# First full version of a chunked RWKV-style block: five engines with hand-placed semaphores, a three-stage software pipeline over eight chunks of eight sequences, and a scan-based recurrence

A Trainium2 kernel in raw Bass, reviewed for correctness before it was run.

## The reference

~~~python
import numpy as np
import jax
import jax.numpy as jnp
def _softmax(x, axis=-1):
    return jax.nn.softmax(x, axis=axis)
def _gelu(x):
    return jax.nn.gelu(x, approximate=True)
def _silu(x):
    return jax.nn.silu(x)
def _sigmoid(x):
    return jax.nn.sigmoid(x)
def _layernorm(x, axis=-1, eps=1e-05):
    m = jnp.mean(x, axis=axis, keepdims=True)
    v = jnp.var(x, axis=axis, keepdims=True)
    return (x - m) / jnp.sqrt(v + eps)
def _scatter_add(tgt, idx, src, axis=0):
    return tgt.at[idx].add(src)
def _segment_sum(src, seg, n):
    return jax.ops.segment_sum(src, seg, n)
kernel_name = 'mk_xattn_seq_d1_seqx_r8_1d617c'
def setup_inputs(seed: int=0):
    np.random.seed(seed)
    _w = jnp.asarray
    def _rec_inputs():
        import jax
        import jax.numpy as jnp
        _rk = jax.random.key(seed)
        x = -0.0002928 + 1 * jax.random.normal(jax.random.fold_in(_rk, 1), (64, 64, 256), jnp.float32)
        _lenS = 64 - jax.random.randint(jax.random.fold_in(_rk, 7), (64,), 0, max(1, 64 // 4) + 1, jnp.int32)
        _lenS2 = 64 - jax.random.randint(jax.random.fold_in(_rk, 8), (64,), 0, max(1, 64 // 4) + 1, jnp.int32)
        _ctx_2048P = jax.random.normal(jax.random.fold_in(_rk, 11), (64, 16, 256), jnp.float32)
        _ctx_2048c = jax.random.dirichlet(jax.random.fold_in(_rk, 511), 0.3 * jnp.ones((16,), jnp.float32), (64, 64))
        _ctx_2048t = jnp.einsum('bsk,bkd->bsd', _ctx_2048c, _ctx_2048P)
        _ctx_2048t = _ctx_2048t * jax.lax.rsqrt(jnp.mean(jnp.square(_ctx_2048t)) + 1e-12) * 0.953939
        ctx_2048 = 0.000189249 + 0.0999589 * (_ctx_2048t + 0.3 * jax.random.normal(jax.random.fold_in(_rk, 611), (64, 64, 256), jnp.float32))
        return (x, ctx_2048)
    x, ctx_2048 = _rec_inputs()
    def _L0_xattn_setup():
        import jax, jax.numpy as jnp
        import numpy as np
        B, L, E, H = (4, 64, 256, 32)
        S = E // H
        EXTRA_MAA, EXTRA_DECAY = (32, 64)
        EPS = 1e-05
        def _ln(x, w, b):
            m = jnp.mean(x, axis=-1, keepdims=True)
            v = jnp.mean((x - m) ** 2, axis=-1, keepdims=True)
            return (x - m) * jax.lax.rsqrt(v + EPS) * w + b
        def _token_shift(xn, prev_row):
            first = (prev_row - xn[:, 0])[:, None]
            rest = xn[:, :-1] - xn[:, 1:]
            return jnp.concatenate([first, rest], axis=1)
        key = jax.random.key(seed)
        ks = jax.random.split(key, 24)
        rn = lambda k, shp, s=1.0: jax.random.normal(k, shp, dtype=jnp.float32) * s
        return dict(x=rn(ks[0], (B, L, E)), state=rn(ks[1], (B, 2 + S, E), 0.1), ln1_w=jnp.ones((E,), jnp.float32), ln1_b=jnp.zeros((E,), jnp.float32), ln2_w=jnp.ones((E,), jnp.float32), ln2_b=jnp.zeros((E,), jnp.float32), maa_x=rn(ks[2], (E,), 0.02), maa_w1=rn(ks[3], (E, 5 * EXTRA_MAA), 0.02), maa_w2=rn(ks[4], (5, EXTRA_MAA, E), 0.02), maa_stack=rn(ks[5], (5, E), 0.02), time_decay=rn(ks[6], (E,), 0.5), decay_w1=rn(ks[7], (E, EXTRA_DECAY), 0.02), decay_w2=rn(ks[8], (EXTRA_DECAY, E), 0.02), faaaa=rn(ks[9], (H, S), 0.1), Wr=rn(ks[10], (E, E), 0.02), Wk=rn(ks[11], (E, E), 0.02), Wv=rn(ks[12], (E, E), 0.02), Wg=rn(ks[13], (E, E), 0.02), Wo=rn(ks[14], (E, E), 0.02), gn_w=jnp.ones((E,), jnp.float32), gn_b=jnp.zeros((E,), jnp.float32), ffn_maa_k=rn(ks[15], (E,), 0.02), ffn_maa_r=rn(ks[16], (E,), 0.02), ffn_Wk=rn(ks[17], (E, E), 0.02), ffn_Wr=rn(ks[18], (E, E), 0.02), ffn_Wv=rn(ks[19], (E, E), 0.02), i=0)
    _L0_xattn_all = _L0_xattn_setup()
    _L0_xattn_in = {k: v for k, v in _L0_xattn_all.items() if k in ('ln1_w', 'ln1_b', 'ln2_w', 'ln2_b', 'maa_x', 'maa_w1', 'maa_w2', 'maa_stack', 'time_decay', 'decay_w1', 'decay_w2', 'faaaa', 'Wr', 'Wk', 'Wv', 'Wg', 'Wo', 'gn_w', 'gn_b', 'ffn_maa_k', 'ffn_maa_r', 'ffn_Wk', 'ffn_Wr', 'ffn_Wv')}
    del _L0_xattn_all
    return {'x': x, 'ctx_2048': ctx_2048, 'L0_xattn_ln1_w': _L0_xattn_in['ln1_w'], 'L0_xattn_ln1_b': _L0_xattn_in['ln1_b'], 'L0_xattn_ln2_w': _L0_xattn_in['ln2_w'], 'L0_xattn_ln2_b': _L0_xattn_in['ln2_b'], 'L0_xattn_maa_x': _L0_xattn_in['maa_x'], 'L0_xattn_maa_w1': _L0_xattn_in['maa_w1'], 'L0_xattn_maa_w2': _L0_xattn_in['maa_w2'], 'L0_xattn_maa_stack': _L0_xattn_in['maa_stack'], 'L0_xattn_time_decay': _L0_xattn_in['time_decay'], 'L0_xattn_decay_w1': _L0_xattn_in['decay_w1'], 'L0_xattn_decay_w2': _L0_xattn_in['decay_w2'], 'L0_xattn_faaaa': _L0_xattn_in['faaaa'], 'L0_xattn_Wr': _L0_xattn_in['Wr'], 'L0_xattn_Wk': _L0_xattn_in['Wk'], 'L0_xattn_Wv': _L0_xattn_in['Wv'], 'L0_xattn_Wg': _L0_xattn_in['Wg'], 'L0_xattn_Wo': _L0_xattn_in['Wo'], 'L0_xattn_gn_w': _L0_xattn_in['gn_w'], 'L0_xattn_gn_b': _L0_xattn_in['gn_b'], 'L0_xattn_ffn_maa_k': _L0_xattn_in['ffn_maa_k'], 'L0_xattn_ffn_maa_r': _L0_xattn_in['ffn_maa_r'], 'L0_xattn_ffn_Wk': _L0_xattn_in['ffn_Wk'], 'L0_xattn_ffn_Wr': _L0_xattn_in['ffn_Wr'], 'L0_xattn_ffn_Wv': _L0_xattn_in['ffn_Wv']}
def reference(x, ctx_2048, L0_xattn_ln1_w, L0_xattn_ln1_b, L0_xattn_ln2_w, L0_xattn_ln2_b, L0_xattn_maa_x, L0_xattn_maa_w1, L0_xattn_maa_w2, L0_xattn_maa_stack, L0_xattn_time_decay, L0_xattn_decay_w1, L0_xattn_decay_w2, L0_xattn_faaaa, L0_xattn_Wr, L0_xattn_Wk, L0_xattn_Wv, L0_xattn_Wg, L0_xattn_Wo, L0_xattn_gn_w, L0_xattn_gn_b, L0_xattn_ffn_maa_k, L0_xattn_ffn_maa_r, L0_xattn_ffn_Wk, L0_xattn_ffn_Wr, L0_xattn_ffn_Wv):
    import jax
    import jax.numpy as jnp
    def _L0_xattn_ref(x, state, ln1_w, ln1_b, ln2_w, ln2_b, maa_x, maa_w1, maa_w2, maa_stack, time_decay, decay_w1, decay_w2, faaaa, Wr, Wk, Wv, Wg, Wo, gn_w, gn_b, ffn_maa_k, ffn_maa_r, ffn_Wk, ffn_Wr, ffn_Wv, i):
        import jax, jax.numpy as jnp
        import numpy as np
        B, L, E, H = (4, 64, 256, 32)
        S = E // H
        EXTRA_MAA, EXTRA_DECAY = (32, 64)
        EPS = 1e-05
        def _ln(x, w, b):
            m = jnp.mean(x, axis=-1, keepdims=True)
            v = jnp.mean((x - m) ** 2, axis=-1, keepdims=True)
            return (x - m) * jax.lax.rsqrt(v + EPS) * w + b
        def _token_shift(xn, prev_row):
            first = (prev_row - xn[:, 0])[:, None]
            rest = xn[:, :-1] - xn[:, 1:]
            return jnp.concatenate([first, rest], axis=1)
        b, l = (x.shape[0], x.shape[1])
        i0 = (2 + S) * i + 0
        i1 = (2 + S) * i + 1
        xn = _ln(x, ln1_w, ln1_b)
        sx = _token_shift(xn, state[:, i1])
        xxx = jnp.tanh((xn + sx * maa_x) @ maa_w1).reshape(b, l, 5, 1, EXTRA_MAA)
        xxx = jnp.matmul(xxx, maa_w2).reshape(b, l, 5, E)
        x5 = xn[:, :, None] + sx[:, :, None] * (maa_stack + xxx)
        w = jnp.exp(-jnp.exp(time_decay + jnp.tanh(x5[:, :, 1] @ decay_w1) @ decay_w2))
        w = w.reshape(b, l, H, S)
        r = (x5[:, :, 3] @ Wr.T).reshape(b, l, H, S)
        k = (x5[:, :, 0] @ Wk.T).reshape(b, l, H, S)
        v = (x5[:, :, 2] @ Wv.T).reshape(b, l, H, S)
        g = jax.nn.silu(x5[:, :, 4] @ Wg.T)
        s0 = state[:, (2 + S) * i + 2:(2 + S) * (i + 1)].reshape(b, H, S, S)
        u = faaaa[None, :, :, None]
        def step(s, rkvw):
            r_t, k_t, v_t, w_t = rkvw
            a = k_t[:, :, :, None] * v_t[:, :, None, :]
            out = jnp.einsum('bhk,bhkd->bhd', r_t, u * a + s)
            return (a + w_t[:, :, :, None] * s, out)
        xs = tuple((jnp.moveaxis(t, 1, 0) for t in (r, k, v, w)))
        _, outs = jax.lax.scan(step, s0, xs)
        att = jnp.moveaxis(outs, 0, 1).reshape(b, l, E)
        a4 = att.reshape(b, l, H, S)
        m = jnp.mean(a4, axis=-1, keepdims=True)
        var = jnp.mean((a4 - m) ** 2, axis=-1, keepdims=True)
        att = ((a4 - m) * jax.lax.rsqrt(var + EPS)).reshape(b, l, E) * gn_w + gn_b
        x = x + att * g @ Wo.T
        xn2 = _ln(x, ln2_w, ln2_b)
        sx2 = _token_shift(xn2, state[:, i0])
        xk = xn2 + sx2 * ffn_maa_k
        xr = xn2 + sx2 * ffn_maa_r
        rr = jax.nn.sigmoid(xr @ ffn_Wr.T)
        kk = jnp.square(jax.nn.relu(xk @ ffn_Wk.T))
        x = x + rr * (kk @ ffn_Wv.T)
        return x
    x = _L0_xattn_ref(x, ctx_2048, L0_xattn_ln1_w, L0_xattn_ln1_b, L0_xattn_ln2_w, L0_xattn_ln2_b, L0_xattn_maa_x, L0_xattn_maa_w1, L0_xattn_maa_w2, L0_xattn_maa_stack, L0_xattn_time_decay, L0_xattn_decay_w1, L0_xattn_decay_w2, L0_xattn_faaaa, L0_xattn_Wr, L0_xattn_Wk, L0_xattn_Wv, L0_xattn_Wg, L0_xattn_Wo, L0_xattn_gn_w, L0_xattn_gn_b, L0_xattn_ffn_maa_k, L0_xattn_ffn_maa_r, L0_xattn_ffn_Wk, L0_xattn_ffn_Wr, L0_xattn_ffn_Wv, 0)
    return x
_drawn_inputs = setup_inputs
def setup_inputs(seed=0):
    import zlib
    import numpy as np
    out = dict(_drawn_inputs(seed))
    spreads = {'L0_xattn_ln1_w': (1.0, 0.561),
     'L0_xattn_ln1_b': (0.0, 0.562),
     'L0_xattn_ln2_w': (1.0, 0.6),
     'L0_xattn_ln2_b': (0.0, 0.8),
     'L0_xattn_gn_w': (1.0, 0.6),
     'L0_xattn_gn_b': (0.0, 0.8)}
    factors = {'ctx_2048': 6.391,
     'L0_xattn_maa_x': 8.0,
     'L0_xattn_maa_w1': 6.979,
     'L0_xattn_maa_w2': 6.961,
     'L0_xattn_maa_stack': 8.0,
     'L0_xattn_time_decay': 2.778,
     'L0_xattn_decay_w1': 8.0,
     'L0_xattn_decay_w2': 8.0,
     'L0_xattn_faaaa': 5.393,
     'L0_xattn_ffn_maa_k': 8.0,
     'L0_xattn_ffn_maa_r': 8.0,
     'L0_xattn_ffn_Wk': 3.049,
     'L0_xattn_ffn_Wr': 8.0,
     'L0_xattn_ffn_Wv': 2.824}
    for name, (base, spread) in spreads.items():
        noise = np.random.default_rng([zlib.crc32(name.encode()), seed]).standard_normal(out[name].shape)
        drawn = base * np.exp(spread * noise) if base else spread * noise
        out[name] = jnp.asarray(drawn.astype(out[name].dtype))
    for name, factor in factors.items():
        out[name] = (out[name] * factor).astype(out[name].dtype)
    return out
~~~

## The kernel

A first version; none has passed the check yet.

The kernel computes the whole layer in fp32: layer norm, token shift, low-rank mixing, the r/k/v/w/g projections, the recurrence, group norm, the output projection and the gated feed-forward. It takes eight chunks of 512 tokens. Each pipeline step runs the projections of chunk i, the recurrence of chunk i-1 and the tail of chunk i-2. The recurrence is one `tensor_tensor_scan` per value channel over eight concatenated sequences, with a zero decay at each sequence start so that the initial state is picked up there. Values go through a DRAM scratch to be replicated over the key partitions, and several SBUF buffers are shared to fit.

~~~python
from contextlib import ExitStack
import concourse.bass as bass
from concourse import mybir
F32 = mybir.dt.float32
ALU = mybir.AluOpType
ACT = mybir.ActivationFunctionType
B, L, E, H = 64, 64, 256, 32
S = E // H
LORA, DECAY = 32, 64
EPS = 1e-5
P = 128
HF = E // P
NB = 8
T = NB * L
NCH = B // NB
TT = T // P
G4 = P // H
JH = S // G4
NQ = JH * HF
VECS = ["ln1_w", "ln1_b", "ln2_w", "ln2_b", "maa_x", "maa0", "maa1", "maa2", "maa3", "maa4",
        "time_decay", "u", "gn_w", "gn_b", "ffn_k", "ffn_r"]
COL = {name: HF * n for n, name in enumerate(VECS)}
MIX_K, MIX_W, MIX_V, MIX_R, MIX_G = range(5)
MIXES = [MIX_V, MIX_K, MIX_W, MIX_R, MIX_G]
LARGE = ["Wr", "Wk", "Wv", "Wg", "Wo", "Fk", "Fr", "Fv"]
def build(nc, x, prev, s0, vecs, w1, w2, dw1, dw2, large, consts, out):
    vscr = nc.dram_tensor("v_scratch", [2, H, S, T], F32, kind="Internal").ap()
    with ExitStack() as ctx:
        def sb(name, shape):
            return ctx.enter_context(nc.sbuf_tensor(name, shape, F32))
        def sem(name):
            return ctx.enter_context(nc.semaphore(name))
        prev_sb = sb("prev_sb", [P, 2, HF, B])
        s0_sb = sb("s0_sb", [P, HF, S, B])
        vec_sb = sb("vec_sb", [P, HF * len(VECS)])
        w1_sb = sb("w1_sb", [P, HF, 2 * P])
        w2_sb = sb("w2_sb", [P, 5, E])
        dw1_sb = sb("dw1_sb", [P, HF, P])
        dw2_sb = sb("dw2_sb", [P, E])
        large_sb = sb("large_sb", [P, len(LARGE), HF, E])
        const_sb = sb("const_sb", [P, 2 * P + HF * P + HF * H])
        gn_half = sb("gn_half", [P, 2 * HF])
        eps_sb = sb("eps_sb", [P, 1])
        neg_half = sb("neg_half", [P, TT])
        ident = const_sb[:, 0:P]
        head_mean = const_sb[:, P:2 * P]
        sum_k_wide = const_sb[:, 2 * P:2 * P + HF * P].rearrange("p (a m) -> p a m", a=HF)
        sum_k = const_sb[:, 2 * P + HF * P:].rearrange("p (a m) -> p a m", a=HF)
        x_tok = sb("x_tok", [P, 2, TT, E])
        st1 = sb("st1", [P, TT, 6])
        mv1 = sb("mv1", [P, TT, 2])
        rs1 = sb("rs1", [P, TT])
        xhat = sb("xhat", [P, TT, E])
        xnp = sb("xnp", [P, HF * NB, L + 1])
        sx = sb("sx", [P, HF, T])
        mix = sb("mix", [P, HF, T])
        th = sb("th", [P, 2, T])
        x5 = sb("x5", [P, 2, HF, T])
        v_sb = sb("v_sb", [P, JH, T])
        k_sb = sb("k_sb", [P, 2, HF, T])
        r_sb = sb("r_sb", [P, 2, HF, T])
        w_sb = sb("w_sb", [P, 2, HF, NB, L])
        thd = sb("thd", [P, T])
        rk = sb("rk", [P, HF, T])
        sg = sb("sg", [P, 2, JH, T])
        bonus = sb("bonus", [P, 2, JH, T])
        vrep = sb("vrep", [P, HF, S, T])
        kv = sb("kv", [P, 2, G4, NB, L])
        att = sb("att", [P, JH, T])
        sq = sb("sq", [P, JH, T])
        rstd = sb("rstd", [P, T])
        xres = sb("xres", [P, TT, E])
        st2 = sb("st2", [P, TT, 6])
        mv2 = sb("mv2", [P, TT, 2])
        rs2 = sb("rs2", [P, TT])
        xn2p = sb("xn2p", [P, HF * NB, L + 1])
        xk = sb("xk", [P, HF, T])
        xr = sb("xr", [P, HF, T])
        trr = sb("trr", [P, TT, E])
        ob = sb("ob", [P, TT, E])
        pa = ctx.enter_context(nc.psum_tensor("pa", [P, 2, T], F32))
        pb = ctx.enter_context(nc.psum_tensor("pb", [P, 2, T], F32))
        pc = ctx.enter_context(nc.psum_tensor("pc", [P, 2, T], F32))
        patt = ctx.enter_context(nc.psum_tensor("patt", [P, JH, T], F32))
        pc_tok = pc[:, :, :].rearrange("p a (t e) -> p (a t) e", e=E)
        in_small, in_w, in_large = sem("in_small"), sem("in_w"), sem("in_large")
        x_in = [sem("x_in0"), sem("x_in1")]
        res_in, v_stored, v_in, out_stored = sem("res_in"), sem("v_stored"), sem("v_in"), sem("out_stored")
        inited, halved, prev1_put, prev2_put, s0_put = [sem(n) for n in ("inited", "halved", "prev1_put", "prev2_put", "s0_put")]
        eps1_added, rstd1_ready, eps2_added, rstd2_ready = [sem(n) for n in ("eps1_added", "rstd1_ready", "eps2_added", "rstd2_ready")]
        st1_ready, mv1_ready, xhat_ready, sx_ready, mix_ready = [sem(n) for n in ("st1_ready", "mv1_ready", "xhat_ready", "sx_ready", "mix_ready")]
        mixed, x5_ready, rk_ready, bonus_ready, sg_ready = [sem(n) for n in ("mixed", "x5_ready", "rk_ready", "bonus_ready", "sg_ready")]
        kv_ready, state_ready, rs_ready = [sem(n) for n in ("kv_ready", "state_ready", "rs_ready")]
        att_ready, cen_ready, scaled, y_ready, x2_ready = [sem(n) for n in ("att_ready", "cen_ready", "scaled", "y_ready", "x2_ready")]
        st2_ready, mv2_ready, xhat2_ready, sx2_ready, xk_ready, xr_ready = [sem(n) for n in ("st2_ready", "mv2_ready", "xhat2_ready", "sx2_ready", "xk_ready", "xr_ready")]
        gated, out_ready = sem("gated"), sem("out_ready")
        xn_ready, th_ready, v_ready, k_ready, thd_ready, r_ready = [sem(n) for n in ("xn_ready", "th_ready", "v_ready", "k_ready", "thd_ready", "r_ready")]
        e_ready, w_ready, tg_ready, sq_ready, ln_ready, rstd_ready = [sem(n) for n in ("e_ready", "w_ready", "tg_ready", "sq_ready", "ln_ready", "rstd_ready")]
        xn2_ready, trr_ready, relu_ready, kk_ready = [sem(n) for n in ("xn2_ready", "trr_ready", "relu_ready", "kk_ready")]
        t1_done, w1_done, x_done, pv_done, pk_done, d1_done, pr_done, d2_done, pg_done, cb_done = [
            sem(n) for n in ("t1_done", "w1_done", "x_done", "pv_done", "pk_done", "d1_done", "pr_done", "d2_done", "pg_done", "cb_done")]
        summed, mean_done, var_done, wo_done, t2_done, rr_done, kk_done, y2_done = [
            sem(n) for n in ("summed", "mean_done", "var_done", "wo_done", "t2_done", "rr_done", "kk_done", "y2_done")]
        tg = sb("tg", [P, JH, T])
        e_buf, kk_buf, xhat2, sx2 = tg, sq, ob, rk
        def vec(name, half):
            return vec_sb[:, COL[name] + half:COL[name] + half + 1]
        def weight(name, kt):
            return large_sb[:, LARGE.index(name), kt, :]
        def by_seq(ap):
            return ap.rearrange("p (b t) -> p b t", b=NB)
        v_in_half = [v_in, sem("v_in1")]
        def x5_slot(n):
            return n % 2
        block = ctx.enter_context(nc.Block())
        @block.sync
        def _(sp):
            def load_x(c, p):
                if c >= 2:
                    sp.wait_ge(xhat_ready, TT * (c - 1))
                sp.dma_start(x_tok[:, p], x[c * T:(c + 1) * T, :].rearrange("(t p) e -> p t e", p=P)).then_inc(x_in[p], 16)
            def store_v(c, p):
                sp.wait_ge(v_ready, c + 1)
                for j in range(JH):
                    sp.dma_start(vscr[p, :, G4 * j:G4 * (j + 1), :].rearrange("h d t -> d h t"), v_sb[:, j, :]).then_inc(v_stored, 16)
            def load_v(c, p, half):
                if half == 0:
                    sp.wait_ge(v_stored, 16 * JH * (c + 1))
                if c >= 1:
                    sp.wait_ge(kv_ready, NQ * (c - 1) + (NQ - 1 if half == 0 else NQ))
                heads = H // HF
                src = vscr[p].rearrange("h d t -> h (d t)")[half * heads:(half + 1) * heads]
                src = src.unsqueeze(1).broadcast_to([heads, S, S * T])
                sp.dma_start(vrep[:, half].rearrange("p d t -> p (d t)"), src).then_inc(v_in_half[half], 16)
            def load_res(c, p):
                if c >= 1:
                    sp.wait_ge(out_ready, c)
                sp.dma_start(xres[:, :, :], x[c * T:(c + 1) * T, :].rearrange("(t p) e -> p t e", p=P)).then_inc(res_in, 16)
            def store_out(c, p):
                sp.wait_ge(out_ready, c + 1)
                sp.dma_start(out[c * T:(c + 1) * T, :].rearrange("(t p) e -> p t e", p=P), ob[:, :, :]).then_inc(out_stored, 16)
            load_x(0, 0)
            sp.dma_start(vec_sb[:, :], vecs).then_inc(in_small, 16)
            sp.dma_start(const_sb[:, :], consts).then_inc(in_small, 16)
            sp.dma_start(prev_sb[:, :, :, :], prev).then_inc(in_small, 16)
            sp.dma_start(w1_sb[:, :, :], w1).then_inc(in_w, 16)
            sp.dma_start(w2_sb[:, :, :], w2).then_inc(in_w, 16)
            sp.dma_start(dw1_sb[:, :, :], dw1).then_inc(in_w, 16)
            sp.dma_start(dw2_sb[:, :], dw2).then_inc(in_w, 16)
            sp.dma_start(large_sb[:, :, :, :], large).then_inc(in_large, 16)
            sp.dma_start(s0_sb[:, :, :, :], s0).then_inc(in_large, 16)
            def step(i, p):
                if i + 1 < NCH:
                    load_x(i + 1, 1 - p)
                if i < NCH:
                    store_v(i, p)
                if 0 <= i - 2:
                    store_out(i - 2, p)
                if 0 <= i - 1 < NCH:
                    load_res(i - 1, 1 - p)
                if i < NCH:
                    load_v(i, p, 0)
                    load_v(i, p, 1)
            for i in range(NCH + 2):
                step(i, i % 2)
            sp.wait_ge(out_stored, 16 * NCH)
            sp.wait_ge(v_stored, 16 * JH * NCH)
        @block.gpsimd
        def _(pool):
            pool.memset(w_sb[:, :, :, :, 0:1], 0.0).then_inc(inited, 1)
            pool.memset(eps_sb[:, :], EPS).then_inc(inited, 1)
            pool.memset(neg_half[:, :], -0.5).then_inc(inited, 1)
            pool.wait_ge(inited, 3)
            pool.wait_ge(in_small, 48)
            pool.tensor_scalar(gn_half[:, :], vec_sb[:, COL["gn_w"]:COL["gn_w"] + 2 * HF], 0.5, None, ALU.mult).then_inc(halved, 1)
            def put_prev(c, dst, row, done):
                src = prev_sb[:, row, :, c * NB:(c + 1) * NB]
                d = dst[:, :, 0:1].rearrange("p (a b) o -> p a (b o)", a=HF)
                pool.tensor_copy(d, src).then_inc(done, 1)
            def rstd_of(c, mv, rs, added, done, mv_ready):
                pool.wait_ge(mv_ready, c + 1)
                pool.tensor_scalar(rs[:, :], mv[:, :, 1], EPS, None, ALU.add).then_inc(added, 1)
                pool.wait_ge(added, c + 1)
                pool.tensor_tensor(rs[:, :], rs[:, :], neg_half[:, :], ALU.pow).then_inc(done, 1)
            def put_s0(c, q):
                j, half = divmod(q, HF)
                if c > 0 or q >= 2:
                    pool.wait_ge(summed, NQ * c + q - 1)
                pool.tensor_copy(kv[:, q % 2, :, :, 0],
                                 s0_sb[:, half, G4 * j:G4 * (j + 1), c * NB:(c + 1) * NB]).then_inc(s0_put, 1)
            def step(i, p):
                if i < NCH:
                    if i >= 1:
                        pool.wait_ge(x5_ready, 5 * i)
                    put_prev(i, xnp, 1, prev1_put)
                    rstd_of(i, mv1, rs1, eps1_added, rstd1_ready, mv1_ready)
                if 0 <= i - 1 < NCH:
                    if i == 1:
                        pool.wait_ge(in_large, 32)
                    put_s0(i - 1, 0)
                    put_s0(i - 1, 1)
                if 0 <= i - 2:
                    if i - 2 >= 1:
                        pool.wait_ge(xr_ready, i - 2)
                    put_prev(i - 2, xn2p, 0, prev2_put)
                    rstd_of(i - 2, mv2, rs2, eps2_added, rstd2_ready, mv2_ready)
                if 0 <= i - 1 < NCH:
                    put_s0(i - 1, 2)
                    put_s0(i - 1, 3)
            for i in range(NCH + 2):
                step(i, i % 2)
        @block.vector
        def _(dve):
            def layer_norm(c, src, st, mv, rs, dst, st_sem, mv_sem, rs_sem, done):
                for t in range(TT):
                    ins = dve.bn_stats(st[:, t, :], src[:, t, :])
                ins.then_inc(st_sem, 1)
                dve.wait_ge(st_sem, c + 1)
                for t in range(TT):
                    ins = dve.bn_aggr(mv[:, t, :], st[:, t, :])
                ins.then_inc(mv_sem, 1)
            def normalize(c, src, mv, rs, dst, rs_sem, done):
                dve.wait_ge(rs_sem, c + 1)
                for t in range(TT):
                    dve.tensor_scalar(dst[:, t, :], src[:, t, :], mv[:, t, 0:1], rs[:, t:t + 1],
                                      ALU.subtract, ALU.mult).then_inc(done, 1)
            def a_stats(c, p):
                dve.wait_ge(x_in[p], 16 * (c // 2 + 1))
                layer_norm(c, x_tok[:, p], st1, mv1, rs1, xhat, st1_ready, mv1_ready, rstd1_ready, xhat_ready)
            def a_norm(c, p):
                if c >= 1:
                    dve.wait_ge(t1_done, c)
                normalize(c, x_tok[:, p], mv1, rs1, xhat, rstd1_ready, xhat_ready)
            def a_shift(c, p):
                dve.wait_ge(xn_ready, HF * (c + 1))
                dve.wait_ge(prev1_put, c + 1)
                dve.tensor_tensor(sx[:, :, :].rearrange("p a (b t) -> p (a b) t", b=NB),
                                  xnp[:, :, 0:L], xnp[:, :, 1:L + 1], ALU.subtract).then_inc(sx_ready, 1)
                dve.wait_ge(sx_ready, c + 1)
                if c >= 1:
                    dve.wait_ge(w1_done, c)
                for a in range(HF):
                    ins = dve.scalar_tensor_tensor(out=by_seq(mix[:, a]), in0=by_seq(sx[:, a]), scalar=vec("maa_x", a),
                                                   in1=xnp[:, NB * a:NB * (a + 1), 1:L + 1], op0=ALU.mult, op1=ALU.add)
                ins.then_inc(mix_ready, 1)
            def a_mix(c, p, n):
                g = MIXES[n]
                src = pa if n == 0 else pb
                dve.wait_ge(x_done, 5 * c + n + 1)
                if n >= 2:
                    dve.wait_ge([pv_done, pk_done, d1_done][n - 2], c + 1)
                elif c >= 1:
                    dve.wait_ge([pg_done, pg_done][n], c)
                slot = x5_slot(n)
                for a in range(HF):
                    ins = dve.scalar_tensor_tensor(out=x5[:, slot, a], in0=src[:, a], scalar=vec(f"maa{g}", a),
                                                   in1=sx[:, a], op0=ALU.add, op1=ALU.mult)
                ins.then_inc(mixed, 1)
                dve.wait_ge(mixed, 5 * c + n + 1)
                dst = x5[:, slot].rearrange("p a (b t) -> p (a b) t", b=NB)
                dve.tensor_tensor(dst, dst, xnp[:, :, 1:L + 1], ALU.add).then_inc(x5_ready, 1)
            def a_rk(c, p):
                dve.wait_ge(r_ready, c + 1)
                dve.wait_ge(k_ready, c + 1)
                if c >= 2:
                    dve.wait_ge(xr_ready, c - 1)
                for a in range(HF):
                    ins = dve.scalar_tensor_tensor(out=rk[:, a], in0=r_sb[:, p, a], scalar=vec("u", a),
                                                   in1=k_sb[:, p, a], op0=ALU.mult, op1=ALU.mult)
                ins.then_inc(rk_ready, 1)
            def a_bonus(c, p):
                dve.wait_ge(cb_done, c + 1)
                dve.tensor_tensor(bonus[:, p], v_sb[:, :, :], pb[:, 0:1, :].broadcast_to([P, JH, T]), ALU.mult).then_inc(bonus_ready, 1)
            def a_gate(c, p):
                dve.wait_ge(tg_ready, c + 1)
                dve.scalar_tensor_tensor(out=sg[:, p], in0=tg[:, :, :], scalar=1.0, in1=pa[:, :, :],
                                         op0=ALU.add, op1=ALU.mult).then_inc(sg_ready, 1)
            def b_quad(c, p, q):
                j, half = divmod(q, HF)
                if q == 0:
                    dve.wait_ge(k_ready, c + 1)
                    dve.wait_ge(r_ready, c + 1)
                    dve.wait_ge(w_ready, c + 1)
                if q < HF:
                    dve.wait_ge(v_in_half[half], 16 * (c + 1))
                if c > 0 or q >= 2:
                    dve.wait_ge(summed, NQ * c + q - 1)
                buf = kv[:, q % 2]
                kk = by_seq(k_sb[:, p, half])[:, :, 0:L - 1]
                vv = vrep[:, half, G4 * j:G4 * (j + 1), :].rearrange("p d (b t) -> p d b t", b=NB)
                for d in range(G4):
                    ins = dve.tensor_tensor(buf[:, d, :, 1:L], vv[:, d, :, 0:L - 1], kk, ALU.mult)
                ins.then_inc(kv_ready, 1)
                dve.wait_ge(kv_ready, NQ * c + q + 1)
                dve.wait_ge(s0_put, NQ * c + q + 1)
                for d in range(G4):
                    flat = buf[:, d].rearrange("p b t -> p (b t)")
                    ins = dve.tensor_tensor_scan(flat, w_sb[:, p, half].rearrange("p b t -> p (b t)"), flat, 0.0, ALU.mult, ALU.add)
                ins.then_inc(state_ready, 1)
                dve.wait_ge(state_ready, NQ * c + q + 1)
                flat = buf.rearrange("p d b t -> p d (b t)")
                dve.tensor_tensor(flat, flat, r_sb[:, p, half:half + 1, :].broadcast_to([P, G4, T]), ALU.mult).then_inc(rs_ready, 1)
            def c_att(c, p):
                dve.wait_ge(summed, NQ * (c + 1))
                if c >= 1:
                    dve.wait_ge(wo_done, c)
                dve.wait_ge(bonus_ready, c + 1)
                dve.tensor_tensor(att[:, :, :], patt[:, :, :], bonus[:, p], ALU.add).then_inc(att_ready, 1)
            def c_center(c, p):
                dve.wait_ge(mean_done, c + 1)
                dve.tensor_tensor(att[:, :, :], att[:, :, :], pc[:, 0:1, :].broadcast_to([P, JH, T]), ALU.subtract).then_inc(cen_ready, 1)
            def c_gate(c, p):
                dve.wait_ge(rstd_ready, c + 1)
                dve.wait_ge(halved, 1)
                for j in range(JH):
                    ins = dve.scalar_tensor_tensor(out=att[:, j], in0=att[:, j], scalar=gn_half[:, j:j + 1],
                                                   in1=rstd[:, :], op0=ALU.mult, op1=ALU.mult)
                ins.then_inc(scaled, 1)
                dve.wait_ge(scaled, c + 1)
                dve.wait_ge(sg_ready, c + 1)
                for j in range(JH):
                    ins = dve.scalar_tensor_tensor(out=att[:, j], in0=att[:, j], scalar=gn_half[:, HF + j:HF + j + 1],
                                                   in1=sg[:, p, j], op0=ALU.add, op1=ALU.mult)
                ins.then_inc(y_ready, 1)
            def c_res(c, p):
                dve.wait_ge(wo_done, c + 1)
                dve.wait_ge(res_in, 16 * (c + 1))
                dve.tensor_tensor(xres[:, :, :], xres[:, :, :], pc_tok, ALU.add).then_inc(x2_ready, 1)
                dve.wait_ge(x2_ready, c + 1)
                layer_norm(c, xres, st2, mv2, rs2, xhat2, st2_ready, mv2_ready, rstd2_ready, xhat2_ready)
            def c_norm(c, p):
                if c >= 1:
                    dve.wait_ge(out_stored, 16 * c)
                normalize(c, xres, mv2, rs2, xhat2, rstd2_ready, xhat2_ready)
            def c_shift(c, p):
                dve.wait_ge(xn2_ready, HF * (c + 1))
                dve.wait_ge(prev2_put, c + 1)
                dve.tensor_tensor(sx2[:, :, :].rearrange("p a (b t) -> p (a b) t", b=NB),
                                  xn2p[:, :, 0:L], xn2p[:, :, 1:L + 1], ALU.subtract).then_inc(sx2_ready, 1)
                dve.wait_ge(sx2_ready, c + 1)
                for dst, name, done in ((xk, "ffn_k", xk_ready), (xr, "ffn_r", xr_ready)):
                    for a in range(HF):
                        ins = dve.scalar_tensor_tensor(out=by_seq(dst[:, a]), in0=by_seq(sx2[:, a]), scalar=vec(name, a),
                                                       in1=xn2p[:, NB * a:NB * (a + 1), 1:L + 1], op0=ALU.mult, op1=ALU.add)
                    ins.then_inc(done, 1)
            def c_out(c, p):
                dve.wait_ge(y2_done, c + 1)
                dve.wait_ge(trr_ready, c + 1)
                dve.scalar_tensor_tensor(out=trr[:, :, :], in0=trr[:, :, :], scalar=1.0, in1=pc_tok,
                                         op0=ALU.add, op1=ALU.mult).then_inc(gated, 1)
                dve.wait_ge(gated, c + 1)
                dve.scalar_tensor_tensor(out=ob[:, :, :], in0=trr[:, :, :], scalar=0.5, in1=xres[:, :, :],
                                         op0=ALU.mult, op1=ALU.add).then_inc(out_ready, 1)
            dve.wait_ge(in_small, 48)
            def step(i, p):
                A, Bc, C = i < NCH, 0 <= i - 1 < NCH, 0 <= i - 2
                a, b, c = i, i - 1, i - 2
                pb_, pcc = 1 - p, p
                if A: a_stats(a, p)
                if C: c_att(c, pcc)
                if A: a_norm(a, p)
                if C: c_center(c, pcc)
                if Bc: b_quad(b, pb_, 0)
                if A: a_shift(a, p)
                if C: c_gate(c, pcc)
                if A: a_mix(a, p, 0)
                if A: a_mix(a, p, 1)
                if C: c_res(c, pcc)
                if Bc: b_quad(b, pb_, 1)
                if A: a_mix(a, p, 2)
                if C: c_norm(c, pcc)
                if A: a_mix(a, p, 3)
                if Bc: b_quad(b, pb_, 2)
                if C: c_shift(c, pcc)
                if A: a_mix(a, p, 4)
                if A: a_rk(a, p)
                if Bc: b_quad(b, pb_, 3)
                if A: a_gate(a, p)
                if A: a_bonus(a, p)
                if C: c_out(c, pcc)
            for i in range(NCH + 2):
                step(i, i % 2)
        @block.scalar
        def _(act):
            def normed(c, src, dst, w, b, done):
                for a in range(HF):
                    act.activation(dst[:, NB * a:NB * (a + 1), 1:L + 1], by_seq(src[:, a]), ACT.Identity,
                                   bias=vec(b, a), scale=vec(w, a)).then_inc(done, 1)
            def a_xn(c, p):
                act.wait_ge(t1_done, c + 1)
                if c >= 1:
                    act.wait_ge(x5_ready, 5 * c)
                normed(c, pa, xnp, "ln1_w", "ln1_b", xn_ready)
            def a_tanh(c, p):
                act.wait_ge(w1_done, c + 1)
                act.activation(th[:, :, :], pb[:, :, :], ACT.Tanh).then_inc(th_ready, 1)
            def a_v(c, p):
                act.wait_ge(pv_done, c + 1)
                if c >= 1:
                    act.wait_ge(bonus_ready, c)
                    act.wait_ge(v_stored, 16 * JH * c)
                act.activation(v_sb[:, :, :], pa[:, :, :], ACT.Copy).then_inc(v_ready, 1)
            def a_k(c, p):
                act.wait_ge(pk_done, c + 1)
                if c >= 2:
                    act.wait_ge(kv_ready, NQ * (c - 1))
                act.activation(k_sb[:, p], pa[:, :, :], ACT.Copy).then_inc(k_ready, 1)
            def a_thd(c, p):
                act.wait_ge(d1_done, c + 1)
                act.activation(thd[:, :], pa[:, 0, :], ACT.Tanh).then_inc(thd_ready, 1)
            def a_r(c, p):
                act.wait_ge(pr_done, c + 1)
                if c >= 2:
                    act.wait_ge(rs_ready, NQ * (c - 1))
                act.activation(r_sb[:, p], pa[:, :, :], ACT.Copy).then_inc(r_ready, 1)
            def a_w(c, p):
                act.wait_ge(d2_done, c + 1)
                for a in range(HF):
                    ins = act.activation(e_buf[:, a], pb[:, a], ACT.Exp, bias=vec("time_decay", a))
                ins.then_inc(e_ready, 1)
                act.wait_ge(e_ready, c + 1)
                if c >= 2:
                    act.wait_ge(state_ready, NQ * (c - 1))
                if c < 2:
                    act.wait_ge(inited, 3)
                act.activation(w_sb[:, p, :, :, 1:L].rearrange("p a b t -> p (a b) t"),
                               e_buf[:, :, :].rearrange("p a (b t) -> p (a b) t", b=NB)[:, :, 0:L - 1],
                               ACT.Exp, scale=-1.0).then_inc(w_ready, 1)
            def a_tg(c, p):
                act.wait_ge(pg_done, c + 1)
                act.wait_ge(w_ready, c + 1)
                act.activation(tg[:, :, :], pa[:, :, :], ACT.Tanh, scale=0.5).then_inc(tg_ready, 1)
            def c_sq(c, p):
                act.wait_ge(cen_ready, c + 1)
                act.activation(sq[:, :, :], att[:, :, :], ACT.Square).then_inc(sq_ready, 1)
            def c_rstd(c, p):
                act.wait_ge(var_done, c + 1)
                if c >= 1:
                    act.wait_ge(scaled, c)
                act.activation(rstd[:, :], pc[:, 1, :], ACT.Ln, bias=eps_sb[:, 0:1]).then_inc(ln_ready, 1)
                act.wait_ge(ln_ready, c + 1)
                act.activation(rstd[:, :], rstd[:, :], ACT.Exp, scale=-0.5).then_inc(rstd_ready, 1)
            def c_xn(c, p):
                act.wait_ge(t2_done, c + 1)
                if c >= 1:
                    act.wait_ge(xr_ready, c)
                normed(c, pc, xn2p, "ln2_w", "ln2_b", xn2_ready)
            def c_rr(c, p):
                act.wait_ge(rr_done, c + 1)
                if c >= 1:
                    act.wait_ge(out_ready, c)
                act.activation(trr[:, :, :], pc_tok, ACT.Tanh, scale=0.5).then_inc(trr_ready, 1)
            def c_kk(c, p):
                act.wait_ge(kk_done, c + 1)
                if c >= 1:
                    act.wait_ge(y2_done, c)
                act.activation(kk_buf[:, :, :], pc[:, :, :], ACT.Relu).then_inc(relu_ready, 1)
                act.wait_ge(relu_ready, c + 1)
                act.activation(kk_buf[:, :, :], kk_buf[:, :, :], ACT.Square).then_inc(kk_ready, 1)
            act.wait_ge(in_small, 48)
            act.wait_ge(inited, 3)
            def step(i, p):
                A, C = i < NCH, 0 <= i - 2
                a, c = i, i - 2
                if A: a_xn(a, p)
                if C: c_sq(c, p)
                if C: c_rstd(c, p)
                if A: a_tanh(a, p)
                if A: a_v(a, p)
                if A: a_k(a, p)
                if C: c_xn(c, p)
                if A: a_thd(a, p)
                if C: c_rr(c, p)
                if A: a_r(a, p)
                if A: a_w(a, p)
                if C: c_kk(c, p)
                if A: a_tg(a, p)
            for i in range(NCH + 2):
                step(i, i % 2)
        @block.tensor
        def _(pe):
            def transposes(dst, src, done):
                for a in range(HF):
                    for t in range(TT):
                        ins = pe.transpose(dst[:, a, t * P:(t + 1) * P], src[:, t, a * P:(a + 1) * P], ident)
                ins.then_inc(done, 1)
            def project(dst, w, src, done):
                for m in range(HF):
                    for a in range(HF):
                        ins = pe.matmul(dst[:, m], w(a)[:, m * P:(m + 1) * P], src[:, a], start=(a == 0), stop=(a == HF - 1))
                ins.then_inc(done, 1)
            def project_tok(w, src, done):
                for t in range(TT):
                    for a in range(HF):
                        ins = pe.matmul(pc_tok[:, t], src[:, a, t * P:(t + 1) * P], w(a), start=(a == 0), stop=(a == HF - 1))
                ins.then_inc(done, 1)
            def t1(c, p):
                pe.wait_ge(xhat_ready, TT * (c + 1))
                if c >= 1:
                    pe.wait_ge(sg_ready, c)
                transposes(pa, xhat, t1_done)
            def w1_unit(c, p):
                pe.wait_ge(mix_ready, c + 1)
                if c >= 1:
                    pe.wait_ge(bonus_ready, c)
                project(pb, lambda a: w1_sb[:, a, :], mix, w1_done)
            def x_unit(c, p, n):
                g = MIXES[n]
                if n == 0:
                    pe.wait_ge(th_ready, c + 1)
                    pe.wait_ge(xn_ready, HF * (c + 1))
                elif n >= 2:
                    pe.wait_ge(mixed, 5 * c + n)
                dst = pa if n == 0 else pb
                for m in range(HF):
                    ins = pe.matmul(dst[:, m], w2_sb[:, g, m * P:(m + 1) * P], th[:, 0 if g < 4 else 1, :], start=True, stop=True)
                ins.then_inc(x_done, 1)
            def p_unit(c, p, n, name, freed, done):
                pe.wait_ge(x5_ready, 5 * c + n + 1)
                if freed is not None:
                    pe.wait_ge(freed, c + 1)
                project(pa, lambda a: weight(name, a), x5[:, x5_slot(n)], done)
            def d1(c, p):
                pe.wait_ge(x5_ready, 5 * c + 3)
                pe.wait_ge(k_ready, c + 1)
                for a in range(HF):
                    ins = pe.matmul(pa[:, 0], dw1_sb[:, a, :], x5[:, x5_slot(2), a], start=(a == 0), stop=(a == HF - 1))
                ins.then_inc(d1_done, 1)
            def d2(c, p):
                pe.wait_ge(thd_ready, c + 1)
                pe.wait_ge(mixed, 5 * (c + 1))
                for m in range(HF):
                    ins = pe.matmul(pb[:, m], dw2_sb[:, m * P:(m + 1) * P], thd[:, :], start=True, stop=True)
                ins.then_inc(d2_done, 1)
            def cb(c, p):
                pe.wait_ge(rk_ready, c + 1)
                pe.wait_ge(e_ready, c + 1)
                for a in range(HF):
                    ins = pe.matmul(pb[:, 0], sum_k_wide[:, a, :], rk[:, a], start=(a == 0), stop=(a == HF - 1))
                ins.then_inc(cb_done, 1)
            def sums(c, p, q):
                j, half = divmod(q, HF)
                pe.wait_ge(rs_ready, NQ * c + q + 1)
                if q == 0 and c >= 1:
                    pe.wait_ge(att_ready, c)
                for d in range(G4):
                    ins = pe.matmul(patt[d * H:(d + 1) * H, j, :], sum_k[:, half, :],
                                    kv[:, q % 2, d].rearrange("p b t -> p (b t)"), start=(half == 0), stop=(half == HF - 1))
                ins.then_inc(summed, 1)
            def mean(c, p):
                pe.wait_ge(att_ready, c + 1)
                if c >= 1:
                    pe.wait_ge(gated, c)
                for j in range(JH):
                    ins = pe.matmul(pc[:, 0], head_mean, att[:, j], start=(j == 0), stop=(j == JH - 1))
                ins.then_inc(mean_done, 1)
            def var(c, p):
                pe.wait_ge(sq_ready, c + 1)
                for j in range(JH):
                    ins = pe.matmul(pc[:, 1], head_mean, sq[:, j], start=(j == 0), stop=(j == JH - 1))
                ins.then_inc(var_done, 1)
            def wo(c, p):
                pe.wait_ge(y_ready, c + 1)
                project_tok(lambda a: weight("Wo", a), att, wo_done)
            def t2(c, p):
                pe.wait_ge(xhat2_ready, TT * (c + 1))
                transposes(pc, xhat2, t2_done)
            def rr(c, p):
                pe.wait_ge(xr_ready, c + 1)
                project_tok(lambda a: weight("Fr", a), xr, rr_done)
            def kk(c, p):
                pe.wait_ge(trr_ready, c + 1)
                project(pc, lambda a: weight("Fk", a), xk, kk_done)
            def y2(c, p):
                pe.wait_ge(kk_ready, c + 1)
                project_tok(lambda a: weight("Fv", a), kk_buf, y2_done)
            pe.wait_ge(in_small, 48)
            pe.wait_ge(in_w, 64)
            pe.wait_ge(in_large, 32)
            def step(i, p):
                A, Bc, C = i < NCH, 0 <= i - 1 < NCH, 0 <= i - 2
                a, b, c = i, i - 1, i - 2
                if C: mean(c, p)
                if A: t1(a, p)
                if C: var(c, p)
                if Bc: sums(b, 1 - p, 0)
                if A: w1_unit(a, p)
                if A: x_unit(a, p, 0)
                if A: x_unit(a, p, 1)
                if C: wo(c, p)
                if A: p_unit(a, p, 0, "Wv", None, pv_done)
                if A: x_unit(a, p, 2)
                if A: p_unit(a, p, 1, "Wk", v_ready, pk_done)
                if A: x_unit(a, p, 3)
                if Bc: sums(b, 1 - p, 1)
                if C: t2(c, p)
                if A: d1(a, p)
                if A: x_unit(a, p, 4)
                if A: p_unit(a, p, 3, "Wr", thd_ready, pr_done)
                if Bc: sums(b, 1 - p, 2)
                if C: rr(c, p)
                if C: kk(c, p)
                if A: d2(a, p)
                if A: p_unit(a, p, 4, "Wg", r_ready, pg_done)
                if Bc: sums(b, 1 - p, 3)
                if A: cb(a, p)
                if C: y2(c, p)
            for i in range(NCH + 2):
                step(i, i % 2)
def kernel(x, ctx_2048, **w):
    import numpy as np
    import concourse.bacc as bacc
    from concourse.bass_utils import run_bass_kernel_spmd as run
    w = {name[len("L0_xattn_"):]: np.asarray(a) for name, a in w.items()}
    x, state = np.asarray(x), np.asarray(ctx_2048)
    def halves(a):
        return np.ascontiguousarray(a.reshape(HF, P, -1).transpose(1, 0, 2))
    def dh(a):
        return a.reshape(*a.shape[:-1], H, S).swapaxes(-1, -2).reshape(a.shape)
    by_name = {"ln1_w": w["ln1_w"], "ln1_b": w["ln1_b"], "ln2_w": w["ln2_w"], "ln2_b": w["ln2_b"], "maa_x": w["maa_x"],
               **{f"maa{g}": w["maa_stack"][g] for g in range(5)}, "time_decay": w["time_decay"],
               "u": w["faaaa"].reshape(E), "gn_w": dh(w["gn_w"]), "gn_b": dh(w["gn_b"]),
               "ffn_k": w["ffn_maa_k"], "ffn_r": w["ffn_maa_r"]}
    vecs = np.concatenate([by_name[n].reshape(HF, P).T for n in VECS], axis=1)
    w1 = np.zeros((E, 2 * P), np.float32)
    w1[:, 0:5 * LORA] = w["maa_w1"]
    w2 = np.zeros((P, 5, E), np.float32)
    for g in range(5):
        row = LORA * g if g < 4 else 0
        w2[row:row + LORA, g] = w["maa_w2"][g]
    dw1 = np.zeros((E, P), np.float32)
    dw1[:, 0:DECAY] = w["decay_w1"]
    dw2 = np.zeros((P, E), np.float32)
    dw2[0:DECAY] = w["decay_w2"]
    mats = {"Wr": w["Wr"].T, "Wk": w["Wk"].T, "Wv": dh(w["Wv"].T), "Wg": dh(w["Wg"].T), "Wo": dh(w["Wo"]).T,
            "Fk": w["ffn_Wk"].T, "Fr": w["ffn_Wr"].T, "Fv": w["ffn_Wv"].T}
    large = np.stack([halves(mats[n]) for n in LARGE], axis=1)
    prev = np.stack([halves(state[:, row].T) for row in range(2)], axis=1)
    s0 = halves(state[:, 2:2 + S].reshape(B, E, S).transpose(1, 2, 0).reshape(E, S * B))
    rows = np.arange(P)
    head_mean = (rows[:, None] % H == rows[None, :] % H) / np.float32(S)
    wide = np.stack([(rows[:, None] // S + a * (P // S) == rows[None, :] % H) for a in range(HF)], axis=1)
    narrow = wide[:, :, 0:H]
    consts = np.concatenate([np.eye(P), head_mean, wide.reshape(P, -1), narrow.reshape(P, -1)], axis=1).astype(np.float32)
    arrays = {"x": x.reshape(B * L, E), "prev": prev, "s0": s0.reshape(P, HF, S, B), "vecs": vecs, "w1": halves(w1), "w2": w2,
              "dw1": halves(dw1), "dw2": dw2, "large": large, "consts": consts}
    nc = bacc.Bacc("TRN2", target_bir_lowering=False, num_devices=1)
    args = []
    for name in list(arrays):
        a = np.ascontiguousarray(arrays.pop(name))
        arrays["in_" + name] = a
        args.append(nc.dram_tensor("in_" + name, a.shape, F32, kind="ExternalInput").ap())
    args.append(nc.dram_tensor("out", (B * L, E), F32, kind="ExternalOutput").ap())
    build(nc, *args)
    r = run(nc, [arrays], core_ids=[0])
    return r.results[0]["out"].reshape(B, L, E)
~~~

## The check

The check is the build for the chip, then a run in the instruction-level simulator with its race detector on. The run must end, and the outputs must be finite and agree with the reference within bounds. The ways it can end:

A. it passes
B. a data race: two accesses to the same memory (SBUF, PSUM or DRAM) that nothing orders, a PSUM bank conflict among them
C. a semaphore race: a wait that different increments can meet, or an increment or clear that is not ordered with a wait and can change what the wait sees
D. deadlock or hang: instructions wait on each other for ever, whether the build finds the cycle, the simulator stops, or the run times out
E. NaN or inf turns up in an output or on the way
F. wrong values: finite, but they differ from the reference by more than the check allows
G. a read of memory that was never written or still holds another tile's data, or an access out of bounds
H. the build refuses the kernel: no space, an operand or instruction that the hardware rules do not allow, or a check of the builder such as low-precision accumulation
I. the chip stops the program with an error

## The review, before the run

**Space.** The SBUF tensors add up to 52,433 floats, or 209,732 bytes per partition. The Trainium skill's SBUF page gives about 208 KiB usable (212,992 bytes), so it fits with about 3 KB spare. `pa`, `pb`, `pc` and `patt` take two banks each, exactly eight. About 80 semaphores are used.

**pa.** Its users are t1, x0, pv, pk, d1, pr and pg. Each write waits for the previous reader: `xn_ready`, `x5_ready`, `v_ready`, `k_ready`, `thd_ready`, `r_ready`, then `sg_ready` for the next t1. The tanh and gate reads of pg are ordered by `tg_ready`.

**pb.** w1 waits for `bonus_ready`. x1 sits behind x0, which waited for `th_ready`. x2 to x4 wait for `mixed` 5c+2 to 5c+4, d2 for 5c+5, and cb for `e_ready`.

**pc.** mean waits for `gated`, var for `sq_ready`, wo for `y_ready`, t2 for `xhat2_ready`, rr for `xr_ready`, kk for `trr_ready` and y2 for `kk_ready`. Each implies that the earlier reader has finished.

**patt.** Accumulation stays open from half 0 to half 1. The four `d` outputs are in different 32-partition quadrants, so their start flags do not clear each other under the skill's PSUM rule. `att_ready` guards reuse.

**kv ring.** Quad q reuses the buffer of q-2, and both Pool and DVE wait for `summed >= NQ*c + q - 1`. For c=1, q=0 that is 3, which is quad 2 of chunk 0. Pool writes only column 0 and DVE's product columns 1 to 63. The scan waits for both `kv_ready` and `s0_put`.

**vrep and v_scratch.** Half 0 is last read by quad 2, and its load waits for `NQ*(c-1)+3`; half 1 waits for `NQ*c`. Rewriting `vscr[p]` at c needs `v_ready`, which needs `bonus_ready` c. That follows the DVE waits on both loads of c-2.

**Shared buffers.**
- `tg`/`e_buf`: a_w(c) follows d2(c), which follows t1(c), which waited for `sg_ready`.
- `sq`/`kk_buf`: PE order and `cen_ready` separate them.
- `ob`/`xhat2`: `out_stored` and `y2_done` cover both directions.
- `rk`/`sx2`: a_bonus waits for `cb_done` one step before c_shift writes.

**DMA semaphores.** Every wait is for the full total issued so far. `x_in` and `v_in` are split by slot, and the next DMA on each is gated behind the earlier wait.

**Same-engine dependences.** In-place chains have their own waits: `mixed`, `state_ready`, `scaled`, `relu_ready`, `ln_ready`, `eps1_added` and `gated`.

**Progress.** Walking step i over all engines closes every wait. Pool serves rstd1 before the state columns, and rstd2 before quads 2 and 3. SP's `load_v(i)` needs nothing later than step i, and its data is used in step i+1. PE reaches wo after x0 and x1, with `y_ready` raised by c_gate, which waits for neither. The edge steps 0, 1, 8 and 9 are guarded by the A, Bc and C conditions.

**Uninitialised reads.** `w_sb` column 0 is cleared for both slots. Column 0 of `xnp`, `xn2p` and `kv` is written before use. Padded weights are zeros.

**Maths.** Shifting decay and k·v by one step gives the state before token t; the `rk` sum supplies the u term. `dh` ordering is consistent across Wv, Wg, gn and Wo: partition = (d%4)·32+h. The 0.5 in `gn_half` cancels the 2 in (tanh+1)·g. `head_mean` sums four d values over two j, divided by 8. State rows 0 and 1 go to the second and first shift, as the reference needs. All data is fp32.

**Least trusted.** Builder acceptance is the weak point:
- The DMAs between `[4,32,512]` and `[128,512]`, and from `[16,8,4096]` to `[128,4096]`, match in element count and order but not in shape.
- `rearrange("p (a b) o -> p a (b o)")` must merge a unit dim behind a stride of 65.
- The matmul into `patt[96:128]` passes no tile position; the skill's TensorE page lists 96 as legal.
- `ALU.pow` is run as a Pool `tensor_tensor`.

None contradicts a known rule.

Chances: A 0.60, B 0.07, C 0.02, D 0.03, E 0.02, F 0.06, G 0.02, H 0.17, I 0.01.

Forecast: A

## The result

The version passed the check.

## Why

The run shows that the build accepted the kernel, the race detector found no fault, the run ended and the values agreed. The rest is read from the code. Every slip named below is not run.

**kv ring.** The ring has two buffers and four quads per chunk. Numbered globally, quad Q = 4c + q reuses the buffer of Q-2. Both Pool and DVE wait with `summed, NQ * c + q - 1`, which is Q-1, the count at which quad Q-2 has been summed. One less, and Pool could write quad 3's column while quad 1 is still in use in that buffer. On DVE, other waits, such as those on `x_done` and `cb_done`, would still order the reuse behind PE's read.

**vrep.** It has one copy, loaded in two halves. Half 0 serves quads 0 and 2, half 1 quads 1 and 3. `(NQ - 1 if half == 0 else NQ)` makes the loads wait for the last product of each half: 4(c-1)+3 and 4c. Releasing half 0 after quad 0 could let the load for chunk 1 overwrite rows that quad 2 of chunk 0 still needs. From step 2 on, SP's earlier `store_out` wait for `out_ready`, which DVE raises after all four quads, also holds the load.

**Sequence joins.** One scan runs over eight sequences end to end. `pool.memset(w_sb[:, :, :, :, 0:1], 0.0)` clears the decay at each start, and `a_w` writes only `1:L` from `0:L - 1`. So column 0 drops the earlier sequence and takes the value from `s0_sb`. Writing the decay unshifted over `0:L` would carry one sequence's state into the next.

**Two token tiles in one bank.** `pc_tok` puts two 256-column tiles in each bank of `pc`. A start flag clears the written-bits of the whole bank in the quadrants it writes. `project_tok` loops over `t` outside and `a` inside, so each tile's sum is complete before the next start. With the loops exchanged, the second tile's start would clear the first tile's bits, and the first tile's second matmul would overwrite that tile's partial sum.

**xk.** `xk_ready` is incremented and never waited on. PE's `kk` waits only for `trr_ready`. The order is indirect: `c_shift` writes `xk` before `xr` on the same engine, `rr` waits for `xr_ready`, and `kk` follows `rr` on PE. Listing `xr` first in the `c_shift` tuple would leave the write of `xk` unordered with its read.

**v_scratch.** Rewriting a slot for chunk c waits for `v_ready`. `a_v` in turn waits for `bonus_ready` of chunk c-1. On DVE, `a_bonus(c-1)` comes after all quads of chunk c-2 in the same step, and those waited for both loads of that slot.

**Progress.** Two orders inside a step are consistent across the engines. PE runs `wo` after both x0 and x1, while DVE runs `c_gate` before `a_mix` 0 and `c_res` after `a_mix` 1. Pool serves `rstd2` before the state columns of quads 2 and 3, while DVE runs `c_norm` before `b_quad` 2. If Pool put quad 2's column before `rstd2`, it would wait only for quad 0's sum, which needs no DVE step after `b_quad` 0, so that change would not hang.

**Builder rules.** The DMAs with equal element counts but different shapes, the unit-dim merge, the output at `patt[96:128]` and Pool's `ALU.pow` were all accepted.

**Not settled.** No run with a part left out is shown, so which waits carry weight is inferred. The distance of the values from their bounds is unknown. The SBUF total leaves about 3 KB, by count rather than by a tool message.

## On a chip

The chip's `Exp`, `Ln` and `Tanh` tables feed the decay, the gates and `rstd`. The ScalarE page of the Trainium skill gives `exp` errors of up to 165 ULP as measured on trn2. How closely the simulator follows those tables is not shown, nor is any chip run.

## The review in hindsight

The forecast of A was right. It was carried by the count of the kv ring ("For c=1, q=0 that is 3, which is quad 2 of chunk 0"), by the separate release points of the two `vrep` halves, and by the reader-before-writer chains for `pa`, `pb` and `pc`.

Two places that needed an argument were passed over. The review says which wait precedes each use of `pc`, but not that `pc_tok` packs two accumulation groups into one bank and relies on `project_tok` finishing each before the next. It also never mentions `xk`, whose own semaphore `xk_ready` has no waiter and whose order rests on the write order in `c_shift`. Both hold, but the code had to be read to know it.

"Walking step i over all engines closes every wait" gives the conclusion with only a few links of the chain. The largest doubt, 0.17 on H, lay on builder acceptance, and all four points it listed were accepted.

## What to carry to other kernels

In a hand-synchronised pipeline, list every semaphore with its waiters. One that is only incremented means that its buffer is ordered through something else or not at all; the chain must be found, and kept when statements are moved.
For a ring of n buffers, number the uses globally and check that each wait reaches the count at which use Q-n has been consumed.
Where several accumulation groups share a PSUM bank and quadrant, check that the loop order finishes one group before the next start flag.
